# A change to a kernel

A Trainium2 kernel in raw Bass. Each change is traced through the code before it is run; then its result is given, and at the end why.

## The inputs

The reference program's inputs, by name, type and shape:

~~~text
L0_attn_x: float32 [32, 256, 128]
L0_attn_qkv_w: float32 [128, 384]
L0_attn_qkv_b: float32 [384]
L0_attn_rq_w: float32 [128, 32]
L0_attn_rq_b: float32 [32]
L0_attn_rkv_w: float32 [128, 64]
L0_attn_rkv_b: float32 [64]
L0_attn_rout_w: float32 [32, 128]
L0_attn_rout_b: float32 [128]
L0_attn_out_w: float32 [128, 128]
L0_attn_out_b: float32 [128]
L0_attn_gl_w: float32 [8, 1]
L0_attn_gr_w: float32 [8, 1]
L0_ffn_weight: float32 [128, 128]
L0_ffn_ln_gamma: float32 [128]
L0_ffn_ln_beta: float32 [128]
L1_attn_W_qkv: float32 [128, 384]
L1_attn_b_qkv: float32 [384]
L1_attn_W_out: float32 [128, 128]
L1_attn_b_out: float32 [128]
L1_attn_w_sur: float32 [128]
L1_attn_b_sur: float32 []
L1_attn_threshold: float32 []
L1_ffn_w1_w: float32 [512, 128]
L1_ffn_w1_s: float32 [512]
L1_ffn_w2_w: float32 [512, 128]
L1_ffn_w2_s: float32 [512]
L1_ffn_h1_w: float32 [512, 512]
L1_ffn_h1_s: float32 [512]
L1_ffn_h2_w: float32 [512, 512]
L1_ffn_h2_s: float32 [512]
L1_ffn_w3_w: float32 [128, 512]
L1_ffn_w3_s: float32 [128]
~~~

## The kernel

This version passes the check below. Parts that the changes do not touch are left out, as marked.

~~~python
from contextlib import ExitStack
import numpy as np
import concourse.bass as bass
from concourse import mybir
F32 = mybir.dt.float32
BF16 = mybir.dt.bfloat16
I32 = mybir.dt.int32
ALU = mybir.AluOpType
ACT = mybir.ActivationFunctionType
AX_X = mybir.AxisListType.X
P = 128
NB, T, D = 32, 256, 128
BLK = T // P
H, HD = 16, 8
HP = H // 2
NLAT, LH, LD = 64, 4, 32
POOL = T // NLAT
HID = 512
HC = HID // P
BANK = 512
# ... lines 21 to 27 left out
PRE = 16
PRE_CHUNKS = NB * T // (P * PRE)
# ... lines 30 to 32 left out
def shape_constants():
# ... lines 34 to 39 left out
    first = own | ((q == 0) & (k == 0))
# ... lines 41 to 44 left out
    c["cau0"] = np.tile(-neg(k <= q), (1, 4)).astype(bf)
# ... lines 46 to 53 left out
    sel = np.zeros((P, H, P), np.float32)
# ... lines 55 to 64 left out
    c["lat_least"] = np.tile(np.where(np.arange(T) < POOL, 3e38, 0.5).astype(np.float32), (2 * LD, 1))
# ... lines 66 to 73 left out
    def __init__(self, sem, per=1, step=1, start=0):
        self.sem, self.per, self.step, self.start = sem, per, step, start
    def at(self, s, n=None):
        n = self.per if n is None else n
        each = self.per * self.step
        return s.t * each + (n * self.step + self.start - s.lag * each)
# ... lines 80 to 96 stand in the diff
            return Run(self.phase, self.t - 1)
        return next(Run(p, self.t - 1) for p in PHASES if p.t0 <= self.t - 1 < p.t0 + p.trips)
class Buffer:
    def __init__(self, ap, uses, full, free):
        self.ap, self.uses, self.full, self.free = ap, uses, full, free
    def use(self, run, name):
        before = 0
# ... lines 104 to 109 left out
class Use:
    def __init__(self, buffer, count):
        self.ap, self.full, self.free, self.count = buffer.ap, buffer.full, buffer.free, count
    def wait_free(self, pe, *sources):
        for one in sources:
            if one.free is not self.free:
                one.wait_drained(pe)
        pe.wait_ge(self.free, self.count + 1)
    def wait_full(self, eng):
        eng.wait_ge(self.full, self.count + 1)
    def wait_drained(self, eng):
        eng.wait_ge(self.free, self.count + 2)
DVE_LINKS = {"norm": 2, "first": 2, "middle": 28, "last": 1, "end": 5}
def bc(ap, shape):
    return ap.to_broadcast(list(shape))
def build(nc, A, out):
    ctx = ExitStack()
    with ctx:
        def sb(name, shape, dt=F32):
            return ctx.enter_context(nc.sbuf_tensor(name, list(shape), dt))
        def sem(name):
            return ctx.enter_context(nc.semaphore(name))
# ... lines 132 to 137 left out
        ident, ident_bf = sb("ident", [P, P]), sb("ident_bf", [P, P], BF16)
        win0, win1 = sb("win0", [P, BANK], BF16), sb("win1", [P, T], BF16)
        cau0 = sb("cau0", [P, BANK], BF16)
        winl = sb("winl", [P, BANK], BF16)
        sel = sb("sel", [P, H, P], BF16)
        lat_cols, lat_rows, lat_least = sb("lat_cols", [P, LH // 2, LD]), sb("lat_rows", [LD, LH]), sb("lat_least", [2 * LD, T])
# ... lines 144 to 148 left out
        w_out0, b_out0 = sb("w_out0", [P, D]), sb("b_out0", [P, D])
        gate_l, gate_r = sb("gate_l", [P, HD]), sb("gate_r", [P, HD])
        w_qs = sb("w_qs", [P, D])
        gam_col, bet_col = sb("gam_col", [P, 1]), sb("bet_col", [P, 1])
# ... lines 153 to 156 left out
        h1t, h2t = sb("h1t", [P, HC, HID]), sb("h2t", [P, HC, HID])
        w3t = sb("w3t", [P, HC, D])
# ... lines 159 to 162 left out
        KEEP = PRE_CHUNKS // 2 * PRE * D
        scratch = zs[:, KEEP:SCOLS]
        w_tern, wn, wr, gam_row, bet_row, s3 = (scratch[:, n * D:(n + 1) * D] for n in range(6))
        pall = scratch[:, 6 * D:8 * D].rearrange("p (e d) -> p e d", e=2)
        pscale, pneg = ([scratch[:, 8 * D + (w * PRE_CHUNKS + c) * PRE:8 * D + (w * PRE_CHUNKS + c + 1) * PRE] for c in range(PRE_CHUNKS)] for w in range(2))
        r1, r2, r3, r4 = (zc[:, KEEP + n * HID:KEEP + (n + 1) * HID] for n in range(4))
# ... lines 169 to 171 left out
        gcol, gall = sb("gcol", [P, 1]), sb("gall", [P, 1])
        thr, nthr = sb("thr", [P, 1]), sb("nthr", [P, 1])
        wcol, wall = sb("wcol", [P, 1]), sb("wall", [P, 1])
# ... lines 175 to 181 left out
        xn_t, xa_t, xq_t = sb("xn_t", [P, T]), sb("xa_t", [P, T]), sb("xq_t", [P, T])
# ... lines 183 to 214 left out
        ctime, sfac, wsmall, poly, small = (sb(n, [P, NV]) for n in ("ctime", "sfac", "wsmall", "poly", "small"))
        x1res, spike = sb("x1res", [P, BLK, D]), sb("spike", [P, BLK])
        zmin, zsq, zsr, zd = (sb(n, [P, BLK * H]) for n in ("zmin", "zsq", "zsr", "zd"))
# ... lines 218 to 223 stand in the diff
        pu = ctx.enter_context(nc.psum_tensor("pu", [P, 2, UNIT], F32))
        pav = ctx.enter_context(nc.psum_tensor("pav", [P, 2 * BANK], F32))
        pm = ctx.enter_context(nc.psum_tensor("pm", [P, 2, BANK], F32))
        N, F, M, L, E, O = "norm", "first", "middle", "last", "end", "out"
        EXP_ORDER, WINDOW_ORDER = (1, 5, 0, 2, 4, 3), (1, 5, 0, 2, 4, 3)
        uses = lambda stage, names: [(stage, n) for n in names]
# ... lines 230 to 236 stand in the diff
            return {n: one for _, n in users}
        score_banks = buffer("unit0", pu[:, 0, :], U0_USES) | buffer("unit1", pu[:, 1, :], U1_USES) | buffer("av", pav[:, :], AV_USES)
        misc_banks = buffer("misc0", pm[:, 0, :], MISC_USES[0]) | buffer("misc1", pm[:, 1, :], MISC_USES[1])
        unit = avuse = lambda run, n: score_banks[n].use(run, n)
        misc = lambda run, n: misc_banks[n].use(run, n)
        early_in, first_in, rest_in, ones_in, passed = sem("early_in"), sem("first_in"), sem("rest_in"), sem("ones_in"), sem("passed")
        zeros_set, cleared = sem("zeros_set"), [sem("cleared0"), sem("cleared1")]
        pre_in = [sem(f"pre_in{c}") for c in range(PRE_CHUNKS)]
# ... lines 245 to 251 stand in the diff
        var0, rstd0, var0b, rstd0b = sig("var0"), sig("rstd0"), sig("var0b"), sig("rstd0b")
        xn_ready, xres_ready, xf_ready = sig("xn_ready"), sig("xres_ready"), sig("xf_ready")
        xq_ready = sig("xq_ready", start=1)
# ... lines 255 to 280 left out
        pool_link = {N: sig("pool_norm", 3), F: sig("pool_first", 2)}
        class Links:
            def __init__(self, eng, counter, seq):
                self.eng, self.counter, self.seq, self.n = eng, counter, seq, 0
            def __call__(self, ins, after=None):
                self.n += 1
                ins.then_inc(self.counter.sem, 1)
                self.eng.wait_ge(self.counter.sem, self.counter.at(self.seq, self.n))
                if after:
                    after(self.eng)
            def end(self):
                assert self.n == self.counter.per, (self.counter.sem, self.n)
# ... lines 293 to 295 left out
        def apart(eng):
            eng.sem_inc(passed, 1)
# ... lines 298 to 307 left out
        def row(ap, n=P):
            return ap.rearrange("(o n) -> o n", o=1).to_broadcast([n, ap.shape[0]])
        def col(ap):
            return ap.rearrange("(p o) -> p o", o=1)
        def given(*names):
            tiles = {"ident": ident, "ident_bf": ident_bf, "win0": win0, "win1": win1, "cau0": cau0, "winl": winl, "sel": sel,
                     "lat_cols": lat_cols, "lat_rows": lat_rows, "lat_least": lat_least, "lat_ones": rv_st}
            return [(tiles[n][:], A[n]) for n in names]
        early = given("ident") + [
            (w_qkv0[:], A["L0_attn_qkv_w"]), (gam_col[:], col(A["L0_ffn_ln_gamma"])), (bet_col[:], col(A["L0_ffn_ln_beta"])),
            (b_qk0[:], A["b_qk0_cols"]), (b_v0[:], row(A["L0_attn_qkv_b"][2 * D:3 * D])),
# ... lines 319 to 328 stand in the diff
        ]
# ... lines 330 to 339 stand in the diff
        x_seq = A["L0_attn_x"].rearrange("b (k p) d -> b p k d", p=P)
        out_seq = out.rearrange("b (k p) d -> b p k d", p=P)
        x_chunk = A["L0_attn_x"].rearrange("b t d -> (b t) d").rearrange("(c n p) d -> c p n d", p=P, n=PRE)
        @block.sync
        def _(sp):
            for s in ahead:
                sp.sem_inc(s.sem, s.start)
            def stack(layer, s, run):
                sp.wait_ge(stacked[layer].sem, stacked[layer].at(s, 0))
                apart(sp)
                sp.wait_ge(parts_ready[layer].sem, parts_ready[layer].at(s))
                apart(sp)
                for side, cols in enumerate((slice(0, T), slice(T, 2 * T))):
                    for part in range(3):
                        slots = [n for n, pair in enumerate(SLOTS) if pair[side] == part]
                        step = slots[1] - slots[0]
                        sp.dma_start(scr[layer, side, :, slots[0]:slots[-1] + 1:step, :],
                                     bc(parts[:, part:part + 1, cols], [P, len(slots), T])).then_inc(scr_written[layer].sem, 16)
                sp.wait_ge(scr_written[layer].sem, scr_written[layer].at(s))
                apart(sp)
                if layer == 0 and run.middle is not None:
                    unit(run, f"exp{EXP_ORDER[-1]}").wait_full(sp)
                    apart(sp)
                if layer == 1 and run.last is not None:
                    unit(run, f"min{UNITS - 1}").wait_full(sp)
# ... lines 365 to 367 left out
                for e in range(2):
                    sp.dma_start(q_st[layer][e * half:(e + 1) * half, :, e, :], by_head(0)[e]).then_inc(stacked[layer].sem, 16)
                if layer:
                    sp.dma_start(k_st[1][:], scr[1, 1].rearrange("(p r) s t -> (r s) p t", p=HP)).then_inc(stacked[1].sem, 16)
                    return
                for e in range(2):
                    sp.dma_start(k_st[0][e * half:(e + 1) * half, :, e, :], by_head(1)[e]).then_inc(stacked[0].sem, 16)
                    sp.dma_start(q_st[0][shift_row(e):shift_row(e) + 2, :, e, :], A["no_shift"]).then_inc(stacked[0].sem, 16)
            def stack_maxima(run, f):
                for part in range(2):
                    if part == 0:
                        sp.wait_ge(shift_hi[0].sem, shift_hi[0].at(f))
                    else:
                        misc(run, "mT").wait_drained(sp)
                    apart(sp)
                    for e in range(2):
                        r = shift_row(e) + part
                        sp.dma_start(q_st[0][r:r + 1, :, e, :], m_t[0][part * MLO + e:part * MLO + H:2, :]).then_inc(m_stacked.sem, 16)
            def load_x(i):
                sp.dma_start(x[:], x_seq[bass.ds(i, 1)].rearrange("o p k d -> p (o k) d")).then_inc(x_in.sem, 16)
            def iteration(run):
                a, f, m, o = run.norm, run.first, run.middle, run.out
                if o:
                    misc(run, "yffn").wait_drained(sp)
                    apart(sp)
                    sp.dma_start(out_seq[bass.ds(o.index(), 1)].rearrange("o p k d -> p (o k) d"), xold[:]).then_inc(out_done.sem, 16)
                if f:
                    stack(0, f, run)
                if a:
                    if f:
                        sp.wait_ge(xres_ready.sem, xres_ready.at(f))
# ... lines 399 to 402 left out
                if f:
                    stack_maxima(run, f)
            def opening(begin, run):
# ... lines 406 to 414 stand in the diff
                    sp.dma_start(k_st[0][shift_row(e):shift_row(e) + 2, :, e, :], A["shift_ones"]).then_inc(ones_in, 16)
                stack(0, run.first, run)
# ... lines 417 to 425 stand in the diff
            sp.wait_ge(out_done.sem, out_done.at(Sequence(NB - 1, 0)))
        @block.vector
        def _(dve):
            V = nc.vector
            n_pre = [0]
            def pre(ins):
                n_pre[0] += 1
                ins.then_inc(pre_link, 1)
                dve.wait_ge(pre_link, n_pre[0])
# ... lines 435 to 442 left out
            def value_weights():
# ... lines 444 to 450 left out
                dve.sem_inc(values_set, 1)
            def latent_gates():
# ... lines 453 to 459 stand in the diff
                    last = V.bn_stats(pst[c][:, n, :], px[c][:, n * D:(n + 1) * D])
                pre(last)
# ... lines 462 to 464 left out
            def chunk_extremes(c):
                dve.wait_ge(pre_normed, c + 1)
                low, high = (px[c][:, k * PRE * D // 2:(k + 1) * PRE * D // 2] for k in range(2))
                if c == 0:
                    V.tensor_tensor(pmost, low, high, ALU.max)
                    pre(V.tensor_tensor(pleast, low, high, ALU.min))
                    return
                for part in (low, high):
                    V.tensor_tensor(pmost, pmost, part, ALU.max)
                    pre(V.tensor_tensor(pleast, pleast, part, ALU.min))
            def columns():
                size = PRE * D // 4
                while size >= D:
                    V.tensor_tensor(pmost[:, 0:size], pmost[:, 0:size], pmost[:, size:2 * size], ALU.max)
                    pre(V.tensor_tensor(pleast[:, 0:size], pleast[:, 0:size], pleast[:, size:2 * size], ALU.min))
                    size //= 2
                by_gamma = lambda a: V.tensor_tensor(pall[:, a, :], (pmost, pleast)[a][:, 0:D], gam_row, ALU.mult)
# ... lines 482 to 498 stand in the diff
                pre(V.tensor_scalar(beta[:], wall[:], 1.0 / (D * D), None, ALU.mult))
                pre(V.tensor_scalar(rbeta[:], beta[:], FFN_EPS, None, ALU.add))
                pre(V.reciprocal(rbeta[:], rbeta[:]))
                pre(V.tensor_scalar(wn, w_tern, rbeta[:], None, ALU.mult))
                pre(V.tensor_scalar(wr, wn, 4.0, -4.0, ALU.min, ALU.max))
                magic = 1.5 * 2.0 ** 23
                pre(V.tensor_scalar(wr, wr, magic, None, ALU.add))
                pre(V.tensor_scalar(wr, wr, -magic, None, ALU.add))
                pre(V.tensor_scalar(wr, wr, 1.0, -1.0, ALU.min, ALU.max))
                V.tensor_scalar(w_qs[:], wr, beta[:], None, ALU.mult).then_inc(weights_ready, 1)
            d4 = lambda a: a[:].rearrange("p k (h d) -> p (k h) d", d=HD)
            def moments(dst_st, dst_mv, dst_ve, src, eps, ready, link):
# ... lines 511 to 516 left out
                V.tensor_scalar(dst_ve[:], dst_mv[:, :, 1], eps, None, ALU.add).then_inc(ready.sem, 1)
# ... lines 518 to 527 left out
            def spiked_norm(use, dst, link):
# ... lines 529 to 535 left out
                last.then_inc(use.free, 1)
            def heads_reduced(u, n, blocks, op, negate):
                heads, width = (8, P) if n < 2 else (4, T)
                h = 8 * n if n < 2 else 4 * (n - 2)
                dst = blocks[0 if n < 2 else 1][:, h:h + heads]
# ... lines 541 to 679 left out
            def clamp_cosh(run, n):
# ... lines 681 to 683 left out
                V.tensor_scalar(zc[:, n * UNIT:(n + 1) * UNIT], u.ap, MIN_COSH, None, ALU.max).then_inc(u.free, 1)
            def least_squares(l):
                dve.wait_ge(zln_ready.sem, zln_ready.at(l))
                z3 = zd[:].rearrange("p (k h) -> p k h", k=BLK)
                V.scalar_tensor_tensor(nmax[1][:], z3, -1.0, z3, ALU.mult, ALU.mult).then_inc(squares_ready.sem, 1)
# ... lines 689 to 694 left out
            def gated(run, name, chunks):
# ... lines 696 to 698 left out
                V.tensor_tensor(h, b, h, ALU.mult).then_inc(u.free, 1)
                if name == "f1_2":
                    u.wait_drained(dve)
                    dve.sem_inc(hid1_ready.sem, 1)
            def attention_out(run, e):
# ... lines 704 to 706 left out
                V.tensor_tensor(xatt[:], u.ap[:, 0:T].rearrange("p (k d) -> p k d", k=BLK), xatt[:], ALU.add).then_inc(u.free, 1)
            def output(run, o):
# ... lines 709 to 714 left out
                V.tensor_tensor(xold[:], u.ap[:, 0:T].rearrange("p (k d) -> p k d", k=BLK), xatt[:], ALU.add).then_inc(u.free, 1)
            def iteration(run):
# ... lines 717 to 730 left out
                if l:
                    heads_reduced(unit(run, "min1"), 1, zblocks, ALU.min, False)
# ... lines 733 to 738 stand in the diff
                if m:
                    attended(run, m, 0)
                    attended(run, m, 1)
                    remote_bias(run)
                    gate_logits(avuse(run, "avT0"), m, link[M])
                if e:
                    shift_lo(run, "mT1", 1, e)
# ... lines 746 to 751 stand in the diff
                    spikes(e, link[E])
                if l:
                    heads_reduced(unit(run, "min3"), 3, zblocks, ALU.min, False)
                if m:
                    layer0_out(run, m)
                    moments(st1, mv1, ve1, x1, LN_EPS, var1, link[M])
                if l:
                    clamp_cosh(run, 3)
                if m:
# ... lines 761 to 766 stand in the diff
                if m:
                    projected1(run, 0, "qkv1a")
                    projected1(run, 1, "qkv1b")
                    minkowski(run, m, link[M])
                    sinh_series(m, link[M])
                    embedding(m, link[M])
# ... lines 773 to 775 left out
                if f:
                    heads_reduced(unit(run, "max0"), 0, nblocks, ALU.max, True).then_inc(unit(run, "max0").free, 1)
                    heads_reduced(unit(run, "max1"), 1, nblocks, ALU.max, True).then_inc(unit(run, "max1").free, 1)
# ... lines 779 to 788 left out
                if f:
                    heads_reduced(unit(run, "max2"), 2, nblocks, ALU.max, True).then_inc(unit(run, "max2").free, 1)
                    heads_reduced(unit(run, "max3"), 3, nblocks, ALU.max, True).then_inc(unit(run, "max3").free, 1)
                if l:
                    clamp_minima(run)
                if f:
                    latent_maxima(run, link[F])
                    heads_reduced(unit(run, "max4"), 4, nblocks, ALU.max, True).then_inc(unit(run, "max4").free, 1)
                    heads_reduced(unit(run, "max5"), 5, nblocks, ALU.max, True).then_inc(unit(run, "max5").free, 1)
# ... lines 798 to 808 left out
            def opening(begin, run):
# ... lines 810 to 818 left out
                pool_tokens(run, f, link)
                chunk_moments(2)
# ... lines 821 to 847 stand in the diff
                chained[0] += 1
                ins.then_inc(pool_pre, 1)
                pool.wait_ge(pool_pre, chained[0])
            def chunk_scales(c):
                pool.wait_ge(pre_var, c + 1)
                mean, var = pmv[c][:, :, 0], pmv[c][:, :, 1]
                own(G.tensor_scalar(pve[:], var, LN_EPS, FFN_LN_EPS, ALU.add, ALU.mult))
                own(G.tensor_tensor(pve[:], pve[:], var, ALU.add))
# ... lines 856 to 865 stand in the diff
                G.tensor_tensor(dst[:], src[:], mhalf[:, 0:BLK], ALU.pow).then_inc(done.sem, 1)
            def power_again(f, link):
                link(G.tensor_tensor(ve2[:], mv[:, :, 1], rs[:], ALU.mult))
                link(G.tensor_tensor(ve2[:], ve2[:], rs[:], ALU.mult), apart)
                link(G.tensor_scalar(ve2[:], ve2[:], FFN_LN_EPS, None, ALU.add))
                G.tensor_tensor(rs2[:], ve2[:], mhalf[:, 0:BLK], ALU.pow).then_inc(rstd0b.sem, 1)
# ... lines 872 to 880 left out
            def normed_again(f):
# ... lines 882 to 885 left out
                for k in range(BLK):
                    last = G.tensor_scalar(xf[:, k, :], xn[:, k, :], rs2[:, k:k + 1], None, ALU.mult)
                last.then_inc(xf_ready.sem, 1)
            def split0(f, link):
                pool.wait_ge(hi_ready[0].sem, hi_ready[0].at(f))
                link(G.tensor_tensor(resid[:], qk_t[:], parts[:, 0, :], ALU.subtract))
# ... lines 892 to 897 stand in the diff
                    apart(pool)
                misc(run, "xT").wait_drained(pool)
                apart(pool)
                G.tensor_scalar(xq_t[:], xa_t[:], thr[:], nthr[:], ALU.min, ALU.max).then_inc(xq_ready.sem, 1)
            def residual0(run, f):
# ... lines 903 to 906 left out
                G.tensor_tensor(xres[:], x[:], bc(b_out0[:].unsqueeze(1), [P, BLK, D]), ALU.add).then_inc(xres_ready.sem, 1)
            def values_mid(run, l):
# ... lines 909 to 913 left out
                G.tensor_copy(v_mid[:], v_new[:]).then_inc(v1_ready.sem, 1)
            def importance_products(run, m):
                misc(run, "embT").wait_full(pool)
                G.tensor_tensor(xs1, xn1[:], bc(w_sur[:].unsqueeze(1), [P, BLK, D]), ALU.mult).then_inc(xs1_ready.sem, 1)
# ... lines 918 to 931 left out
            def sum_cosh(l, n):
                c = slice(n * UNIT, (n + 1) * UNIT)
                pool.wait_ge(sqrt_done.sem, sqrt_done.at(l, n + 1))
                G.tensor_tensor(zs[:, c], zc[:, c], zs[:, c], ALU.add).then_inc(sum_done.sem, 1)
            def sum_minima(l):
                pool.wait_ge(zsr_ready.sem, zsr_ready.at(l))
                G.tensor_tensor(zsr[:], zsq[:], zsr[:], ALU.add).then_inc(zsum_ready.sem, 1)
            def attended_input(run, e):
                if run.out:
                    misc(run, "yffn").wait_drained(pool)
# ... lines 942 to 944 left out
                G.tensor_copy(xatt[:], x1res[:]).then_inc(xatt_ready.sem, 1)
            def residual1(run, l):
                if run.end:
                    pool.wait_ge(xatt_ready.sem, xatt_ready.at(run.end))
                G.tensor_tensor(x1res[:], x1[:], bc(b_out1[:].unsqueeze(1), [P, BLK, D]), ALU.add).then_inc(x1res_ready.sem, 1)
            def values1(run, l):
# ... lines 951 to 954 left out
                G.tensor_copy(v_st[1][:, :, :, 0:HD], v_mid[:].rearrange("p k (h d) -> p k h d", d=HD)).then_inc(vst_ready.sem, 1)
            def iteration(run):
# ... lines 957 to 965 left out
                if l:
                    values_mid(run, l)
# ... lines 968 to 973 stand in the diff
                    split0(f, link[F])
                    clip_input(run, f)
# ... lines 976 to 999 left out
            def opening(begin, run):
                a, f = run.norm, run.first
                of_norm = lambda r: Links(pool, pool_link[N], r.norm)
                power(rs, ve, var0, rstd0, begin.norm)
# ... lines 1004 to 1027 stand in the diff
        def _(act):
            S = nc.scalar
            act.wait_ge(zeros_set, 1)
            zeros = lambda shape: bc(zero[:], shape)
            def clear(n):
                if n == 0:
                    S.activation(k_st[0][:].rearrange("p h e t -> p (h e t)"), zeros([P, HP * 2 * T]), ACT.Copy)
                S.activation(q_st[n][:].rearrange("p h e t -> p (h e t)"), zeros([P, HP * 2 * T]), ACT.Copy).then_inc(cleared[n], 1)
                S.activation(m_t[n][:], zeros([P, T]), ACT.Copy)
                S.activation(v_st[n][:].rearrange("p k h c -> p (k h c)"), zeros([P, BLK * H * 32]), ACT.Copy).then_inc(zeros_set, 1)
                act.wait_ge(zeros_set, 2 + 2 * n)
                S.activation(v_st[n][:].rearrange("p k h c -> p (k h) c")[:, :, HD], bc(minus1[:], [P, BLK * H]), ACT.Copy, scale=-1.0).then_inc(zeros_set, 1)
            def chunk_normed(c):
                act.wait_ge(pre_scale, c + 1)
                for n in range(PRE):
                    tile = px[c][:, n * D:(n + 1) * D]
# ... lines 1044 to 1055 stand in the diff
                S.activation(parts[:, 0, :], qk_t[:], ACT.Copy).then_inc(hi_ready[layer].sem, 1)
            def operands0(run, f):
                u = misc(run, "qk")
# ... lines 1059 to 1062 left out
                S.activation(qk_t[:, T:2 * T], u.ap[:, T:2 * T], ACT.Identity, bias=b_qk0[:, 1:2]).then_inc(u.free, 1)
                u.wait_drained(act)
                hi_part(0, run.last, f)
            def copied(u, dst, src):
                u.wait_full(act)
                S.activation(dst, src, ACT.Copy).then_inc(u.free, 1)
            def shift_part(run, name, layer):
                u, rows = misc(run, name), H
                u.wait_full(act)
                S.activation(m_t[layer][0:rows, :], u.ap[0:rows, 0:T], ACT.Copy).then_inc(shift_hi[layer].sem, 1)
            def latent_weights(run, m):
# ... lines 1074 to 1076 left out
                S.activation(prob_q[:], lscore[:], ACT.Exp, scale=SCALE).then_inc(prob_q_ready.sem, 1)
            def weights0(run, n):
                u = unit(run, f"exp{n}")
                u.wait_full(act)
                S.activation(prob0[:, n * UNIT:(n + 1) * UNIT], u.ap, ACT.Exp, scale=SCALE).then_inc(u.free, 1)
            def gate_exp(m):
                act.wait_ge(glog_ready.sem, glog_ready.at(m))
                S.activation(gexp[:], glog[:], ACT.Exp, scale=-1.0).then_inc(gexp_ready.sem, 1)
            def importance_exp(l):
                act.wait_ge(imp_ready.sem, imp_ready.at(l))
                S.activation(eimp[:], imp[:], ACT.Exp, scale=-1.0).then_inc(eimp_ready.sem, 1)
            def norm_exps(m, link):
# ... lines 1089 to 1093 left out
                S.activation(eneg[:], nom[:], ACT.Exp, scale=-1.0).then_inc(exps_ready.sem, 1)
            def operands1(run, m):
                u = misc(run, "embT")
                u.wait_full(act)
                if run.first:
                    act.wait_ge(parts_ready[0].sem, parts_ready[0].at(run.first))
                S.activation(qk_t[:], u.ap, ACT.Copy).then_inc(u.free, 1)
# ... lines 1101 to 1107 left out
            def gelu(layer, done):
                flat = layer[:].rearrange("p c t -> p (c t)")
                S.activation(flat, flat, ACT.Gelu).then_inc(done.sem, 1)
            def gelu_of(u, layer):
                u.wait_full(act)
                S.activation(layer[:].rearrange("p c t -> p (c t)"), u.ap, ACT.Gelu).then_inc(u.free, 1)
# ... lines 1114 to 1123 left out
            def minima_log(l):
                act.wait_ge(zsum_ready.sem, zsum_ready.at(l))
                S.activation(zd[:], zsr[:], ACT.Ln).then_inc(zln_ready.sem, 1)
            def log(l, n):
                c = slice(n * UNIT, (n + 1) * UNIT)
                act.wait_ge(sum_done.sem, sum_done.at(l, n + 1))
                S.activation(zs[:, c], zs[:, c], ACT.Ln).then_inc(ln_done.sem, 1)
            def square_log(l, n):
                c = slice(n * UNIT, (n + 1) * UNIT)
                act.wait_ge(ln_done.sem, ln_done.at(l, n + 1))
                S.activation(zs[:, c], zs[:, c], ACT.Square).then_inc(sq_done.sem, 1)
            def weights1(run, n):
# ... lines 1136 to 1140 left out
                if n < 2:
                    dst = prob1[:, 8 * n:8 * n + 8, 0:P]
                else:
                    dst = prob1[:, 4 * (n - 2):4 * (n - 1), P:3 * P]
                width = P if n < 2 else 2 * P
                S.activation(dst, u.ap.rearrange("p (h c) -> p h c", c=width), ACT.Exp, scale=-4.0 * SCALE).then_inc(u.free, 1)
                if n == UNITS - 1:
                    u.wait_drained(act)
                    act.sem_inc(exp1_done.sem, 1)
            def iteration(run):
                a, f, m, l, e, o = run.norm, run.first, run.middle, run.last, run.end, run.out
                link = links_of(act, act_link, run)
                S.preload_act_table_set(LOG_EXP)
                if e:
                    minima_log(e)
                if m:
# ... lines 1157 to 1163 stand in the diff
                    weights0(run, 2)
                    weights0(run, 4)
                    weights0(run, 3)
# ... lines 1167 to 1229 left out
                for one in link.values():
                    one.end()
            def opening(begin, run):
# ... lines 1233 to 1244 stand in the diff
        def _(pe):
            PE = nc.tensor
            def scores_by_query(u, layer, n, masks):
# ... lines 1248 to 1264 left out
                last.then_inc(u.full, 1)
            def scores_by_key(u, n):
# ... lines 1267 to 1275 left out
                last.then_inc(u.full, 1)
            def squares_by_key(run, u, l, n):
                pe.wait_ge(sq_done.sem, sq_done.at(l, n + 1))
                if n == 0:
                    misc(run, "mT1").wait_drained(pe)
# ... lines 1281 to 1294 left out
            def attend(use, layer, v, m=None):
                first = lambda h: prob1[:, h, 0:T] if layer else prob0[:, h * T:(h + 1) * T]
# ... lines 1297 to 1312 left out
                if v == 1:
                    last.then_inc(use.full, 1)
            def attended_t(use, use_t):
# ... lines 1316 to 1319 left out
                last.then_inc(use_t.full, 1)
            def transposed(u, srcs):
# ... lines 1322 to 1324 left out
                last.then_inc(u.full, 1)
            def maxima_t(u, layer):
# ... lines 1327 to 1330 left out
                last.then_inc(u.full, 1)
            def project0(run):
# ... lines 1333 to 1335 left out
                PE.matmul(u.ap[:, T:2 * T], w_qkv0[:, D:2 * D], xn_t[:], start=True, stop=True).then_inc(u.full, 1)
            def project_latent(run, f):
# ... lines 1338 to 1342 left out
                PE.matmul(u.ap[:, T + NLAT:T + NLAT + LD], pooled[:].rearrange("p a l -> p (a l)"), w_rkv[:, LD:2 * LD], start=True, stop=True).then_inc(u.full, 1)
            def project_values0(run):
                u = misc(run, "v")
                u.wait_free(pe, misc(run, "xT"))
                for k in range(BLK):
                    last = PE.matmul(u.ap[:, k * H * VC:(k + 1) * H * VC], xn_t[:, k * P:(k + 1) * P], w_v0[:].rearrange("p h c -> p (h c)"), start=True, stop=True)
                last.then_inc(u.full, 1)
            def latent_scores(run, m):
                u = misc(run, "lmax")
                u.wait_free(pe)
                pe.wait_ge(rk_ready.sem, rk_ready.at(m))
# ... lines 1354 to 1359 stand in the diff
                u.wait_free(pe)
                for p in range(LH // 2):
                    for k in range(BLK):
                        o = p * T + k * P
                        last = PE.transpose(u.ap[:, o:o + P], prob_q[:, k, 2 * p:2 * p + 2, :].rearrange("p h l -> p (h l)"), ident[:])
                last.then_inc(u.full, 1)
            def latent_attend(run, m):
# ... lines 1367 to 1373 left out
                last.then_inc(u.full, 1)
            def latent_project(run):
# ... lines 1376 to 1379 left out
                last.then_inc(u.full, 1)
# ... lines 1381 to 1383 left out
            def layer0_out(run, m):
                u = misc(run, "y0")
                u.wait_free(pe, misc(run, "mixT"))
                pe.wait_ge(xq_ready.sem, xq_ready.at(m))
# ... lines 1388 to 1391 left out
                last.then_inc(u.full, 1)
            def project1(run, k, name):
                u = misc(run, name)
                u.wait_free(pe, misc(run, "x1T"))
                PE.matmul(u.ap[:, 0:3 * D], xn1_t[:, k * P:(k + 1) * P], w_qkv1[:], start=True, stop=True).then_inc(u.full, 1)
            def feed1(run, u, c, of):
# ... lines 1398 to 1402 left out
                if c == of[-1]:
                    last.then_inc(u.full, 1)
            def feed(u, w, src, c):
# ... lines 1406 to 1409 left out
                if c == HC - 1:
                    last.then_inc(u.full, 1)
            def feed_out(run, k):
# ... lines 1413 to 1418 left out
                if k == BLK - 1:
                    last.then_inc(u.full, 1)
# ... lines 1421 to 1423 left out
            def output(run):
                u = misc(run, "y1")
                u.wait_free(pe, misc(run, "yT"))
# ... lines 1427 to 1429 left out
                last.then_inc(u.full, 1)
            def iteration(run):
# ... lines 1432 to 1454 left out
                if l:
                    scores_by_query(unit(run, "min2"), 1, 2, (cau0,))
                if m:
                    scores_by_key(unit(run, "exp4"), 4)
                if f:
# ... lines 1460 to 1465 stand in the diff
                if m:
                    attend(avuse(run, "av0"), 0, 0, m)
# ... lines 1468 to 1573 left out
def kernel(**inputs):
# ... lines 1575 to 1577 left out
    arrays, A = {}, {}
# ... lines 1579 to 1582 left out
    for name, a in laid.items():
        arrays[f"in_{name}"] = a
        A[name] = nc.dram_tensor(f"in_{name}", list(a.shape), mybir.dt.from_np(a.dtype), kind="ExternalInput").ap()
# ... lines 1586 to 1589 left out
~~~

## The check

Each version is built for the chip and then run in the instruction-level simulator with its race detector on. The run must end, and the outputs must be finite and agree with the reference within bounds. A version can fail by a data race, a semaphore race, a deadlock, NaN or inf, wrong values, a read of memory that it has not written, or a refusal by the build. The simulator fills memory that was never written with NaN and refuses most reads of bytes that still belong to an earlier tile.

## Change 1, to the kernel above

~~~diff
--- before.py
+++ after.py
@@ -80,17 +80,19 @@
 class Phase:
     def __init__(self, t0, trips, stages):
         self.t0, self.trips, self.stages = t0, trips, stages
+QUANTISE = 1
 LAG = {"norm": -1, "first": 0, "middle": 1, "last": 2, "end": 3, "out": 4}
 def pipeline_phases():
     deepest = max(LAG.values())
     at_work = lambda t: tuple(n for n, lag in LAG.items() if 0 <= t - lag < NB)
-    single = lambda t: Phase(t, 1, at_work(t))
+    single = lambda t: Phase(t, 1, at_work(t) + (("weights",) if t == QUANTISE else ()))
     head, tail = range(min(LAG.values()), deepest + 1), range(NB - 1, NB + deepest)
     return [single(t) for t in head] + [Phase(deepest + 1, NB - deepest - 2, tuple(LAG))] + [single(t) for t in tail]
 PHASES = pipeline_phases()
 class Run:
     def __init__(self, phase, t):
         self.phase, self.t = phase, t
+        self.quantise = "weights" in phase.stages
         self.norm, self.first, self.middle, self.last, self.end, self.out = (Sequence(t, LAG[n]) if n in phase.stages else None for n in LAG)
     def before(self):
         if self.phase.trips > 1:
@@ -218,6 +220,7 @@
         prob1 = prob0[:].rearrange("p (h c) -> p h c", h=H)
         y1 = local
         hid1, hid2, hid3 = (sb(n, [P, HC, T]) for n in ("hid1", "hid2", "hid3"))
+        xa_first = x1res[:].rearrange("p k d -> p (k d)")
         pmost, pleast = (hid[:].rearrange("p c t -> p (c t)") for hid in (hid2, hid3))
         xatt, xold = sb("xatt", [P, BLK, D]), sb("xold", [P, BLK, D])
         scr = nc.dram_tensor("scr", [2, 2, P, len(SLOTS), T], BF16, kind="Internal").ap()
@@ -230,7 +233,7 @@
         U0_USES = uses(M, ["exp0"]) + uses(L, ["min2"]) + uses(M, ["avT0"]) + uses(L, ["min3", "min4"]) + uses(E, ["sub3", "sub5", "av1", "avT1"]) + uses(F, ["max2", "max4"]) + uses(M, ["f1_2"])
         U1_USES = uses(L, ["min0"]) + uses(M, ["exp2", "exp4"]) + uses(E, ["f3", "sub1"]) + uses(F, ["max0"]) + uses(L, ["f2"])
         AV_USES = uses(M, ["exp1", "exp5"]) + uses(L, ["min1"]) + uses(M, ["exp3", "av0"]) + uses(E, ["sub0", "sub2", "sub4"]) + uses(F, ["max1"]) + uses(L, ["min5"]) + uses(F, ["max3", "max5"]) + uses(M, ["f1_0"])
-        MISC_USES = [uses(O, ["yffn"]) + uses(F, ["qk"]) + uses(E, ["mT1"]) + uses(F, ["v"]) + uses(M, ["qkv1a"]) + uses(F, ["rqkv"]) + uses(E, ["yT"]),
+        MISC_USES = [uses(O, ["yffn"]) + uses(F, ["qk"]) + uses("weights", ["extremes"]) + uses(E, ["mT1"]) + uses(F, ["v"]) + uses(M, ["qkv1a"]) + uses(F, ["rqkv"]) + uses(E, ["yT"]),
                      uses(F, ["xT"]) + uses(M, ["lexp", "lo", "rem", "mixT", "y0", "x1T", "qkv1b", "embT"]) + uses(F, ["lmax", "mT"]) + uses(E, ["y1"])]
         def buffer(name, ap, users):
             one = Buffer(ap, users, sem(name + "_full"), sig(name + "_free", start=1).sem)
@@ -245,7 +248,7 @@
         values_set = sem("values_set")
         pre_var, pre_scale, pre_normed = sem("pre_var"), sem("pre_scale"), sem("pre_normed")
         pool_pre = sem("pool_pre")
-        cols_ready, all_ready = sem("cols_ready"), sem("all_ready")
+        cols_ready = sem("cols_ready")
         weights_ready = sem("weights_ready")
         pre_link = sem("pre_link")
         x_in = sig("x_in", 1, 16)
@@ -319,10 +322,10 @@
             (gate_l[:], row(A["L0_attn_gl_w"].rearrange("a o -> (a o)"))),
         ]
         first = [
-            (b_out0[:], row(A["L0_attn_out_b"])),
             (w_rq[:], A["L0_attn_rq_w"]), (b_rq[:], col(A["L0_attn_rq_b"])), (w_rkv[:], A["L0_attn_rkv_w"]),
             (b_rk[:], col(A["L0_attn_rkv_b"][0:LD])), (b_rv[:], row(A["L0_attn_rkv_b"][LD:2 * LD])),
         ] + given("lat_rows", "lat_cols", "lat_ones", "ident_bf", "win0", "win1", "winl") + [
+            (b_out0[:], row(A["L0_attn_out_b"])), (lat_least[:], A["lat_least"]), (w_out0[:], A["L0_attn_out_w"]),
             (w_rout[0:LD, 0:D], A["L0_attn_rout_w"]), (w_rout[LD:2 * LD, 0:D], A["L0_attn_rout_w"]), (b_rout[:, 0:D], row(A["L0_attn_rout_b"])),
             (gate_r[:], row(A["L0_attn_gr_w"].rearrange("a o -> (a o)"))), (w_tern, A["L0_ffn_weight"]),
             (gam_row, row(A["L0_ffn_ln_gamma"])), (bet_row, row(A["L0_ffn_ln_beta"])),
@@ -330,10 +333,10 @@
         rest = [
             (w1t[:], A["w1t"]), (w2t[:], A["w2t"]), (r1, row(A["L1_ffn_w1_s"])), (r2, row(A["L1_ffn_w2_s"])),
             (w_qkv1[:], A["L1_attn_W_qkv"]), (b_qk1[:], row(A["L1_attn_b_qkv"][0:2 * D])), (b_v1[:], row(A["L1_attn_b_qkv"][2 * D:3 * D])),
-            (w3t[:], A["w3t"].rearrange("(c p) n -> p c n", p=P)), (s3, row(A["L1_ffn_w3_s"])), (w_out0[:], A["L0_attn_out_w"]),
+            (w3t[:], A["w3t"].rearrange("(c p) n -> p c n", p=P)), (s3, row(A["L1_ffn_w3_s"])),
             (r3, row(A["L1_ffn_h1_s"])), (r4, row(A["L1_ffn_h2_s"])),
             (h1t[:], A["h1t"].rearrange("(c p) n -> p c n", p=P)), (h2t[:], A["h2t"].rearrange("(c p) n -> p c n", p=P)),
-        ] + given("lat_least", "cau0", "sel") + [
+        ] + given("cau0", "sel") + [
             (w_out1[:], A["L1_attn_W_out"]), (b_out1[:], row(A["L1_attn_b_out"])), (w_sur[:], row(A["L1_attn_w_sur"])),
             (b_sur[:], row(A["L1_attn_b_sur"])), (thresh[:], row(A["L1_attn_threshold"])),
         ]
@@ -406,9 +409,13 @@
                 load_x(begin.norm.index())
                 for dst, src in early:
                     sp.dma_start(dst, src).then_inc(early_in, 16)
-                for c in range(PRE_CHUNKS):
+                batches = [], first[:8], first[8:16], first[16:]
+                for c in (0, 1, 2, 3):
+                    if c > 1:
+                        for dst, src in batches[c - 1]:
+                            sp.dma_start(dst, src).then_inc(first_in, 16)
                     sp.dma_start(px[c].rearrange("p (n d) -> p n d", d=D), x_chunk[c]).then_inc(pre_in[c], 16)
-                for dst, src in first:
+                for dst, src in batches[-1]:
                     sp.dma_start(dst, src).then_inc(first_in, 16)
                 sp.wait_ge(cleared[0], 1)
                 for e in range(2):
@@ -417,9 +424,9 @@
                 sp.wait_ge(xres_ready.sem, xres_ready.at(run.first))
                 apart(sp)
                 load_x(run.norm.index())
+                stack_maxima(run, run.first)
                 for dst, src in rest:
                     sp.dma_start(dst, src).then_inc(rest_in, 16)
-                stack_maxima(run, run.first)
                 sp.wait_ge(cleared[1], 1)
             opening(*opening_runs)
             phases(sp, iteration)
@@ -453,7 +460,8 @@
                 dve.wait_ge(first_in, 16 * len(first))
                 gate_columns(w_rout[:, 0:D], 2 * LD, gate_r, w_rout[:, D:D + H])
                 gate_columns(b_rout[:, 0:D], P, gate_r, b_rout[:, D:D + H])
-                V.tensor_reduce(out=wcol[:], in_=w_tern, axis=AX_X, op=ALU.add, apply_absolute_value=True).then_inc(cols_ready, 1)
+                pre(V.tensor_reduce(out=wcol[:], in_=w_tern, axis=AX_X, op=ALU.add, apply_absolute_value=True))
+                V.tensor_copy(wn, bc(wcol[:], [P, P])).then_inc(cols_ready, 1)
             def chunk_moments(c):
                 dve.wait_ge(pre_in[c], 16)
                 for n in range(PRE):
@@ -482,17 +490,24 @@
                 by_gamma(0)
                 pre(by_gamma(1))
                 pre(V.tensor_tensor(pall, pall, bc(bet_row.unsqueeze(1), [P, 2, D]), ALU.add))
-                V.tensor_reduce(out=gcol[:], in_=pall.rearrange("p e d -> p (e d)"), axis=AX_X, op=ALU.max,
-                                apply_absolute_value=True).then_inc(cols_ready, 1)
+                pre(V.tensor_reduce(out=gcol[:], in_=pall.rearrange("p e d -> p (e d)"), axis=AX_X, op=ALU.max, apply_absolute_value=True))
+                V.tensor_copy(wr, bc(gcol[:], [P, P])).then_inc(cols_ready, 1)
+            def deep_weights():
+                for w, scale in ((h1t, r3), (h2t, r4)):
+                    V.tensor_tensor(w[:], w[:], bc(scale.unsqueeze(1), [P, HC, HID]), ALU.mult)
+                V.tensor_tensor(w3t[:], w3t[:], bc(s3.unsqueeze(1), [P, HC, D]), ALU.mult)
             def layer1_weights():
                 dve.wait_ge(rest_in, 16 * len(rest))
-                V.tensor_tensor(w3t[:], w3t[:], bc(s3.unsqueeze(1), [P, HC, D]), ALU.mult)
                 V.scalar_tensor_tensor(w1t[:], w1t[:], 0.5, r1, ALU.mult, ALU.mult)
                 V.tensor_tensor(w2t[:], w2t[:], r2, ALU.mult)
                 V.tensor_scalar(w_qkv1[:, D:2 * D], w_qkv1[:, D:2 * D], -1.0, None, ALU.mult)
                 V.tensor_scalar(b_qk1[:, D:2 * D], b_qk1[:, D:2 * D], -1.0, None, ALU.mult)
-            def ternary_weights():
-                dve.wait_ge(all_ready, 2)
+            def ternary_weights(run):
+                u = misc(run, "extremes")
+                u.wait_full(dve)
+                V.tensor_reduce(out=wall[:], in_=u.ap[:, 0:P], axis=AX_X, op=ALU.add)
+                pre(V.tensor_reduce(out=gall[:], in_=u.ap[:, P:2 * P], axis=AX_X, op=ALU.max))
+                dve.sem_inc(u.free, 1)
                 lim = float(np.float32(QB - FFN_EPS)) / QB
                 V.tensor_scalar(thr[:], gall[:], lim, None, ALU.mult)
                 V.tensor_scalar(nthr[:], gall[:], -lim, None, ALU.mult)
@@ -733,6 +748,8 @@
                     clamp_cosh(run, 1)
                 if m:
                     latent_norm(run, link[M])
+                if run.quantise:
+                    ternary_weights(run)
                 if l:
                     heads_reduced(unit(run, "min2"), 2, zblocks, ALU.min, False)
                     clamp_cosh(run, 2)
@@ -746,6 +763,8 @@
                 if m:
                     gated_norm(avuse(run, "avT0"))
                     mix(m, link[M])
+                if run.quantise:
+                    layer1_weights()
                 if f:
                     pool_tokens(run, f, link[F])
                 if e:
@@ -761,6 +780,8 @@
                     normed1(run, m)
                 if f:
                     values0(run, f)
+                if run.quantise:
+                    deep_weights()
                 if l:
                     heads_reduced(unit(run, "min4"), 4, zblocks, ALU.min, False)
                     clamp_cosh(run, 4)
@@ -821,27 +842,24 @@
                 dve.wait_ge(zeros_set, 3)
                 values0(run, f)
                 chunk_moments(3)
+                chunk_extremes(0)
                 latent_gates()
                 latent_projections(run, f)
-                chunk_extremes(0)
-                chunk_extremes(1)
                 latent_maxima(run, link)
                 for n in range(UNITS):
                     heads_reduced(unit(run, f"max{n}"), n, nblocks, ALU.max, True).then_inc(unit(run, f"max{n}").free, 1)
                 dve.wait_ge(x_in.sem, x_in.at(a))
                 moments(st, mv, ve, x, LN_EPS, var0, of_norm(run))
                 shift_lo(run, "mT", 0, f)
+                chunk_extremes(1)
                 chunk_extremes(2)
                 chunk_extremes(3)
                 columns()
-                layer1_weights()
-                ternary_weights()
             opening(*opening_runs)
             phases(dve, iteration)
         @block.gpsimd
         def _(pool):
             G = nc.gpsimd
-            RMAX, RADD = bass.bass_isa.ReduceOp.max, bass.bass_isa.ReduceOp.add
             pool.wait_ge(zeros_set, 1)
             chained = [0]
             def own(ins):
@@ -856,10 +874,6 @@
                 own(G.tensor_tensor(pscale[c], pve[:], mhalf[:, 0:PRE], ALU.pow))
                 own(G.tensor_tensor(prs[:], mean, bc(minus1[:], [P, PRE]), ALU.mult))
                 G.tensor_tensor(pneg[c], prs[:], pscale[c], ALU.mult).then_inc(pre_scale, 1)
-            def scaled_weights():
-                pool.wait_ge(rest_in, 16 * len(rest))
-                for w, scale in ((h1t, r3), (h2t, r4)):
-                    G.tensor_tensor(w[:], w[:], bc(scale.unsqueeze(1), [P, HC, HID]), ALU.mult)
             d4 = lambda a: a[:].rearrange("p k (h d) -> p (k h) d", d=HD)
             def power(dst, src, var, done, s):
                 pool.wait_ge(var.sem, var.at(s))
@@ -892,6 +906,9 @@
                 apart(pool)
                 link(G.tensor_copy(parts[:, 1, :], resid[:]))
                 G.tensor_tensor(parts[:, 2, :], resid[:], parts[:, 1, :], ALU.subtract).then_inc(parts_ready[0].sem, 1)
+            def clip_first(m):
+                pool.wait_ge(weights_ready, 1)
+                G.tensor_scalar(xq_t[:], xa_first, thr[:], nthr[:], ALU.min, ALU.max).then_inc(xq_ready.sem, 1)
             def clip_input(run, f):
                 if run.middle:
                     misc(run, "y0").wait_drained(pool)
@@ -968,6 +985,8 @@
                 if m:
                     window(run, 4)
                     window(run, 3)
+                if run.quantise:
+                    clip_first(m)
                 if l:
                     residual1(run, l)
                 if f:
@@ -1004,24 +1023,15 @@
                 normed(begin, begin.norm)
                 power_again(begin.norm, of_norm(begin))
                 normed_again(begin.norm)
-                chunk_scales(0)
+                split0(f, Links(pool, pool_link[F], f))
+                for c in range(PRE_CHUNKS):
+                    chunk_scales(c)
                 pool.wait_ge(first_in, 16 * len(first))
                 residual0(run, f)
-                split0(f, Links(pool, pool_link[F], f))
-                chunk_scales(1)
-                chunk_scales(2)
-                chunk_scales(3)
                 power(rs, ve, var0, rstd0, a)
                 normed(run, a)
                 power_again(a, of_norm(run))
                 normed_again(a)
-                pool.wait_ge(cols_ready, 1)
-                G.partition_all_reduce(wall[:], wcol[:], P, RADD).then_inc(all_ready, 1)
-                pool.wait_ge(cols_ready, 2)
-                G.partition_all_reduce(gall[:], gcol[:], P, RMAX).then_inc(all_ready, 1)
-                scaled_weights()
-                pool.wait_ge(weights_ready, 1)
-                clip_input(run, f)
             opening(*opening_runs)
             phases(pool, iteration)
         @block.scalar
@@ -1044,12 +1054,13 @@
                     last = S.activation(tile, tile, ACT.Identity, bias=pneg[c][:, n:n + 1], scale=pscale[c][:, n:n + 1])
                 last.then_inc(pre_normed, 1)
             LOG_EXP, SQRT, GELU = "natural_log_exp_and_others", "sqrt_and_others", "gelu_and_others"
-            def transposes0(run, f):
+            def transposes0(run, f, plain):
                 u = misc(run, "xT")
                 u.wait_full(act)
                 S.activation(xn_t[:], u.ap[:, 0:T], ACT.Copy)
-                act.wait_ge(xq_ready.sem, xq_ready.at(f, 0))
-                S.activation(xa_t[:], u.ap[:, T:2 * T], ACT.Identity, bias=bet_col[:], scale=gam_col[:]).then_inc(u.free, 1)
+                if not run.quantise:
+                    act.wait_ge(xq_ready.sem, xq_ready.at(f, 0))
+                S.activation(plain, u.ap[:, T:2 * T], ACT.Identity, bias=bet_col[:], scale=gam_col[:]).then_inc(u.free, 1)
             def hi_part(layer, other, s):
                 if other:
                     act.wait_ge(scr_written[1 - layer].sem, scr_written[1 - layer].at(other))
@@ -1157,7 +1168,7 @@
                     latent_weights(run, m)
                     weights0(run, 1)
                 if f:
-                    transposes0(run, f)
+                    transposes0(run, f, xa_t[:])
                 if m:
                     weights0(run, 5)
                     weights0(run, 0)
@@ -1233,12 +1244,14 @@
                 f = run.first
                 clear(0)
                 act.wait_ge(early_in, 16 * len(early))
-                transposes0(run, f)
+                transposes0(run, f, xa_first)
                 operands0(run, f)
-                for c in range(PRE_CHUNKS):
-                    chunk_normed(c)
+                clear(1)
+                chunk_normed(0)
+                chunk_normed(1)
+                chunk_normed(2)
                 shift_part(run, "mT", 0)
-                clear(1)
+                chunk_normed(3)
             opening(*opening_runs)
             phases(act, iteration)
         @block.tensor
@@ -1354,6 +1367,12 @@
                 for k in range(BLK):
                     PE.matmul(u.ap[:, k * T:(k + 1) * T], rq_t[:, k * P:(k + 1) * P], rk_m[:].rearrange("p h l -> p (h l)"), start=(k == 0), stop=False)
                 PE.matmul(u.ap, ident_bf[:], winl[:], start=False, stop=True).then_inc(u.full, 1)
+            def extremes_t(run):
+                u = misc(run, "extremes")
+                u.wait_free(pe)
+                pe.wait_ge(cols_ready, 2)
+                PE.transpose(u.ap[:, 0:P], wn, ident[:])
+                PE.transpose(u.ap[:, P:2 * P], wr, ident[:]).then_inc(u.full, 1)
             def latent_weights_t(run, m):
                 u = misc(run, "lexp")
                 pe.wait_ge(prob_q_ready.sem, prob_q_ready.at(m))
@@ -1460,6 +1479,8 @@
                     project0(run)
                 if m:
                     scores_by_key(unit(run, "exp3"), 3)
+                if run.quantise:
+                    extremes_t(run)
                 if e:
                     unit(run.before(), "f2").wait_drained(pe)
                     feed(unit(run, "f3"), h2t, hid2, 0)
~~~

### Trace

1. Hunks in order.
- `QUANTISE = 1` adds a stage "weights" to `single(1)`, and `Run.quantise` reports it.
- `xa_first` is a view of `x1res`, [P, 256].
- misc0's use list gains "extremes" between "qk" and "mT1".
- `all_ready` goes.
- `first` gains `lat_least` and `w_out0`, moves `b_out0`, and is issued in batches. `rest` loses the two.
- SP issues `stack_maxima` before `rest`.
- DVE broadcasts `wcol` into `wn` and `gcol` into `wr`. `deep_weights`, `layer1_weights` and `ternary_weights` move to t=1. The opening's extremes are reordered.
- Pool loses its all-reduces and `scaled_weights`, gains `clip_first`, and has its opening reordered.
- ACT writes `xa_first` in the opening, skips one wait at t=1, and moves `clear(1)`.
- PE gains `extremes_t`.

2. Does the new stage occur exactly once? `head` is range(-1, 5), so t=1 is a single phase of one trip. The openings use t=-1 and t=0, where `quantise` is False. The tail starts at t=31. One occurrence, traced with constants.

3. Are all `first` DMAs issued? The length is 5+7+3+7 = 22. At c=2 the loop sends `batches[1]` = first[:8]; at c=3 `batches[2]` = first[8:16]; then `batches[-1]` = first[16:]. `batches[0]` is empty and c=0,1 send none. That is 22 increments of 16, equal to `16 * len(first)`, all before `sp.wait_ge(cleared[0], 1)`.

4. Which rest tiles are needed before the DVE's new wait on `rest_in` at t=1? `w_out0` and `lat_least` now fall under `first_in`, which DVE waits for in `latent_gates` and Pool before `residual0`. `w_qkv1` feeds `project1`, which waits for x1T drained. x1T follows `normed1`, which follows `layer1_weights` on DVE ("if run.quantise: layer1_weights()" stands before `layer0_out`). `w_sur` is read by Pool after `misc(run, "embT").wait_full(pool)`, later in the same chain. `b_out1` is first read by `residual1` at t=2. `cau0` appears with `min2`, a stage-L use, so t=2. The uses of `sel` are left out. `h1t`, `h2t` and `w3t` serve f2, f3 and yffn at t≥2, after `deep_weights`.

5. Do the scratch bytes survive until t=1? `w_tern`, `wn`, `wr` and `s3` lie in `zs` past KEEP, `r1` to `r4` in `zc` past KEEP. Printed writers that name `zc` and `zs` are `clamp_cosh`, under `if l`, first at t=2, and its followers, and `clamp_cosh` is on DVE after the readers. Other aliases such as `xs1` are defined in lines left out.

6. `xq_ready` counts, start 1. The opening no longer raises it. At t=1 `clip_first` gives 2; `layer0_out` waits for 1+(1+1-1) = 2. `clip_input` at t=1 gives 3, after `misc(run, "y0").wait_drained(pool)`, so `xq_t` is not overwritten early. At t=2 `transposes0` waits `at(f,0)` = 3 and `layer0_out` waits 3. In the tail the same differences hold. At t=1 ACT would have waited for 2, which hangs on ternary weights; the skip is sound because `xa_t` has no earlier reader: t=0's value sits in `xa_first`.

7. Is `xa_first` ordered for Pool? `clip_first` waits only for `weights_ready`. ACT's write ends with xT's `u.free`; PE waits for it in `project_values0` through `wait_free(pe, misc(run, "xT"))`; `v` reaches DVE `values0`, and DVE later raises `weights_ready`. So the write is ordered. Who overwrites `x1res`? `residual1`, under `if l`, at t=2, on Pool after `clip_first` and after DVE and PE have used its result. `thr` and `nthr` are issued before several `pre` waits that precede `weights_ready`.

8. `extremes_t`: PE waits `cols_ready` ≥ 2, whose two increments come from DVE tensor_copies in program order. `wn` and `wr` are [P,128] fp32 SBUF, `ident` fp32; the outputs are columns 0:128 and 128:256 of misc0, inside one bank. Does the second transpose destroy the first? The Trainium skill's PSUM page states that a flag clears bits, not data, and nothing accumulates here. Row p of the output holds all 128 values of `wcol`, so the add-reduce gives the total on every partition, and the max-reduce likewise. The sum's rounding order may differ from the Pool reduction, a last-bit matter.

9. DVE reads the bank after `wait_full`; the second reduce goes through `pre`, so both are complete before `dve.sem_inc(u.free, 1)`. DVE is a FIFO, and the link is on the later reduce. `wn` and `wr` are overwritten only after `wait_full`, when PE has read them. Each reduce has one PSUM input, legal.

10. Can misc0's order lock up? At t=1 the order is qk, extremes, v, qkv1a, rqkv. PE's wait needs `operands0` on ACT to free qk. qk is projected before exp3 and `extremes_t`. ACT's lines after `weights0(run, 3)` are left out, so the place of `operands0` cannot be read; if it stood behind `gate_exp`, which needs avT0, a cycle would arise. Nothing printed places it there. Next, v waits for `ternary_weights`, which stands after `latent_norm`. In the steady loop v waits for mT1, drained by `shift_lo` on DVE, after `latent_norm` and `gate_logits`. So PE must already issue lo and avT0 before v, and the new wait asks for less. The count itself comes from `Buffer.use`, whose body is left out; "weights" is in `phase.stages` for it to find.

11. Pool blocks at `clip_first` until `weights_ready`. Before it stand `window(4)` and `window(3)`, after it `split0`. DVE's path to `ternary_weights` at t=1 is `latent_norm` and extremes. `split0` only feeds SP's stack for f, later than both. No printed line makes extremes wait on `split0`.

12. Opening order. Pool: `split0` needs ACT's `operands0`, which precedes `clear(1)` and the chunks. `chunk_scales(0..3)` need `chunk_moments(3)`, which DVE runs before `chunk_extremes(0)`. ACT normalises chunks 0 to 2, then `shift_part` waits for mT, which needs DVE's heads; DVE before those needs only `pre_normed` 1. `chunk_normed(3)` follows, then DVE's extremes 1 to 3. `residual0` lets SP load x, which DVE's `moments` awaits. SP's `stack_maxima` needs shift_hi and `shift_lo`, neither of which needs `rest`. `clear(1)` waits zeros_set 4, raised by its own v_st write (1, 2 and 3 came earlier). No cycle appears.

13. Removed waits: `all_ready` has no remaining reader; Pool's wait on `rest_in` stood in `scaled_weights`, which goes. `r3` and `r4` are now read on DVE after `layer1_weights` waited. `rest` being later is harmless to consumers by step 4.

14. Forecast: no printed line yields a fault. The riskiest new access is Pool's read of `xa_first` in `x1res`, closed by the xT drain inside `project_values0` and by `weights_ready`. The remaining doubt is a hang through the unseen place of `operands0` on ACT, then an unseen alias of the scratch. A pass is expected.

Verdict before the run: it passes the check (chance of passing: 77 in 100).

### Result

The version passed the check. It also gave the right result on a Trainium2 chip.

## Why change 1 passed

A near version failed with a data race:

~~~text
RaceCondition: Single-core race (core 0)
READ(lat_least) without proper synchronization with prior op WRITE(lat_least) that updates rest_in to 240, but this READ only waited on rest_in >= 0. The prior op is SDMA packets on HWDGE queue of SP (qSPDynamicHW) engines 0,1,2,3,4,5,6,7,8,9,10,11,12,13,14,15 (#63 on engine 0).
Prior Instruction I-139 :  SP DMACopy out=[dt.float32@lat_least_set:[[256, 64], [1, 256]]] in=[dt.float32@in_lat_least_set:[[256, 64], [1, 256]]] queue=qSPDynamicHW mode=Copy oob_is_err=True cce_op=AluOpType.bypass single_packet=False ant_dge_precooked=False  update:S[rest_in]+=16
[cut]
~~~

From that version to this one:

~~~diff
--- before.py
+++ after.py
@@ -326,5 +326,5 @@
             (b_rk[:], col(A["L0_attn_rkv_b"][0:LD])), (b_rv[:], row(A["L0_attn_rkv_b"][LD:2 * LD])),
         ] + given("lat_rows", "lat_cols", "lat_ones", "ident_bf", "win0", "win1", "winl") + [
-            (b_out0[:], row(A["L0_attn_out_b"])),
+            (b_out0[:], row(A["L0_attn_out_b"])), (lat_least[:], A["lat_least"]), (w_out0[:], A["L0_attn_out_w"]),
             (w_rout[0:LD, 0:D], A["L0_attn_rout_w"]), (w_rout[LD:2 * LD, 0:D], A["L0_attn_rout_w"]), (b_rout[:, 0:D], row(A["L0_attn_rout_b"])),
             (gate_r[:], row(A["L0_attn_gr_w"].rearrange("a o -> (a o)"))), (w_tern, A["L0_ffn_weight"]),
@@ -334,8 +334,8 @@
             (w1t[:], A["w1t"]), (w2t[:], A["w2t"]), (r1, row(A["L1_ffn_w1_s"])), (r2, row(A["L1_ffn_w2_s"])),
             (w_qkv1[:], A["L1_attn_W_qkv"]), (b_qk1[:], row(A["L1_attn_b_qkv"][0:2 * D])), (b_v1[:], row(A["L1_attn_b_qkv"][2 * D:3 * D])),
-            (w3t[:], A["w3t"].rearrange("(c p) n -> p c n", p=P)), (s3, row(A["L1_ffn_w3_s"])), (w_out0[:], A["L0_attn_out_w"]),
+            (w3t[:], A["w3t"].rearrange("(c p) n -> p c n", p=P)), (s3, row(A["L1_ffn_w3_s"])),
             (r3, row(A["L1_ffn_h1_s"])), (r4, row(A["L1_ffn_h2_s"])),
             (h1t[:], A["h1t"].rearrange("(c p) n -> p c n", p=P)), (h2t[:], A["h2t"].rearrange("(c p) n -> p c n", p=P)),
-        ] + given("lat_least", "cau0", "sel") + [
+        ] + given("cau0", "sel") + [
             (w_out1[:], A["L1_attn_W_out"]), (b_out1[:], row(A["L1_attn_b_out"])), (w_sur[:], row(A["L1_attn_w_sur"])),
             (b_sur[:], row(A["L1_attn_b_sur"])), (thresh[:], row(A["L1_attn_threshold"])),
~~~

The likeliest break was the move of DVE's only printed `rest_in` wait. `layer1_weights` ran in the opening; it now runs under `if run.quantise`, at t=1, after `latent_norm` and `mix`. Any `rest` tile consumed before that point has lost its wait.

The near version left `lat_least` and `w_out0` in `rest`. Counting its list, `lat_least` is the 15th entry, and 15 × 16 = 240, the value in the message. The read had "only waited on rest_in >= 0". The message as cut does not name the reader; likely it is `latent_norm`, whose body is left out. In the kernel before the change, the opening's `layer1_weights`, with `dve.wait_ge(rest_in, 16 * len(rest))`, stood before every iteration.

This version lists both tiles in `first`. DVE meets `dve.wait_ge(first_in, 16 * len(first))` in the opening's `latent_gates`, with 22 × 16 = 352, before any iteration. For `w_out0` the order likely reaches PE's `layer0_out` through DVE's `mix` and the mixT chain; no run shows that race separately.

The rule comes from the message and matches the DMA skill page: a reader must be ordered after the DMA's completion, here by its increments, and issue order alone does not do that. The `rest` tiles used later follow DVE's t=1 wait.

The trace in hindsight. The forecast was right. Step 4 decided it: it asked which `rest` tiles are needed before the new wait, and put `lat_least` and `w_out0` under `first_in`. Its count in step 3 (22) and the `xq_ready` values in step 6 recount correctly.

Step 13's conclusion holds. In the old opening Pool's later reads of `w_sur` and `b_out1` were also ordered by `pool.wait_ge(weights_ready, 1)`, which DVE raised after `layer1_weights` had waited for `rest_in`. They are now ordered through DVE's t=1 wait, as step 4 traced for `w_sur`.

Step 11 is false where it says that `split0` "only feeds SP's stack for f": ACT's `operands1` also waits for `parts_ready[0]`, which `split0` raises. Its conclusion stands, because `operands1` first waits for embT, which comes after y0 and so after `clip_first`.

Steps 4 (`sel`), 5 (`xs1`) and 10 (`operands0`, `Buffer.use`) rested on left-out lines. The pass settles the hang feared in step 10 and shows no alias fault for step 5.

To carry over. When a wait on a group of loads moves later on an engine, list every tile of that group and find each first consumer between the old place and the new; each needs another completed-load wait, here by moving the tile to the group awaited earlier.
